# A change to a kernel

A Trainium2 kernel in Tile for eight cores. Each change is traced through the code before it is run; then its result is given, and at the end why.

## The inputs

From the reference program:

~~~python
kernel_name = 'mk_conv_seq_d2_conv_nchw512_r2_0c22c0'
~~~

The reference program's inputs, by name, type and shape, before any split over the cores:

~~~text
x: bfloat16 [4, 256, 32, 32]
L0_conv_Wb: bfloat16 [256, 256]
L0_conv_Wc: bfloat16 [256, 256]
L0_conv_Wd: bfloat16 [256, 256]
L0_conv_gamma: bfloat16 [1]
L1_conv_gamma: bfloat16 [256]
L1_conv_beta: bfloat16 [256]
L1_conv_wq: bfloat16 [256, 256]
L1_conv_bq: bfloat16 [256]
L1_conv_wk: bfloat16 [256, 256]
L1_conv_bk: bfloat16 [256]
L1_conv_wv: bfloat16 [256, 256]
L1_conv_bv: bfloat16 [256]
L1_conv_wp: bfloat16 [256, 256]
L1_conv_bp: bfloat16 [256]
~~~

## The kernel

This version passes the check below. Parts that the changes do not touch are left out, as marked.

~~~python
import contextlib
from concourse import bass, mybir
from concourse.libnrt import (
    PhysicalAddress,
    get_dma_mask_from_physical,
    logical_to_physical_core_id,
)
BF = mybir.dt.bfloat16
F32 = mybir.dt.float32
I32 = mybir.dt.int32
ACT = mybir.ActivationFunctionType
ALU = mybir.AluOpType
AX = mybir.AxisListType
ET = mybir.EngineType
P = 128
GROUPS = [list(range(8))]
CHUNKS = [(0, 128), (128, 128), (256, 128), (384, 128)]
NORM2_MAX = 480.0
RECIP_MIN, RECIP_MAX = 1e-30, 1e24
def input_shard_spec():
    return {"x": (("core_a", "core_b"), None, None, None)}
def _phys(arm, rank):
    lg = arm.logical - arm.logical % 8 + rank
    return logical_to_physical_core_id(lg, arm.node_id_4)
def _route(arm, rank):
    ph = _phys(arm, rank)
    pa = PhysicalAddress.from_phys(ph, node_id=arm.node_id_4)
    mask = get_dma_mask_from_physical(arm.pa.phys, pa.phys)
    return dict(pid=pa.pnc, routing_id=pa.rid, dma_engine_mask=mask)
def _incs(arm, ranks):
    return sum(
        bin(get_dma_mask_from_physical(_phys(arm, r), arm.pa.phys)).count("1")
        for r in ranks
    )
def kernel(tc, ins, outs):
# ... lines 36 to 38 left out
    Exp = ACT.Exp
# ... lines 40 to 42 left out
    with contextlib.ExitStack() as es:
        cst = es.enter_context(tc.tile_pool(name="cst", bufs=1))
        big = es.enter_context(tc.tile_pool(name="big", bufs=1))
        wk = es.enter_context(tc.tile_pool(name="wk", bufs=2))
        sm = es.enter_context(tc.tile_pool(name="sm", bufs=4))
        psb = es.enter_context(
            tc.tile_pool(name="psb", bufs=2, space=bass.MemoryType.PSUM)
        )
        psm = es.enter_context(
            tc.tile_pool(name="psm", bufs=4, space=bass.MemoryType.PSUM)
        )
        def mm(*a, **k):
            k.setdefault("skip_group_check", True)
            return pe.matmul(*a, **k)
        st_p = cst.tile([P, 4], F32, name="st_p")
        dTp = big.tile([P, 4, 257], BF, name="dTp")
        kp = big.tile([P, 2, 512], BF, name="kp")
        vp = big.tile([P, 4, 4, 65], BF, name="vp")
        fl8 = cst.tile([1, 8, 1], F32, name="fl8")
        gats = [
            [big.tile([P, 2, 2, 2, w], BF, name="gat%d%d" % (c, sd)) for sd in range(2)]
            for c, (n0, w) in enumerate(CHUNKS)
        ]
        fx1p = big.tile([P, 2, 512], BF, name="fx1p")
        fgat = big.tile([P, 8, 1024], BF, name="fgat")
        def wload(name, eng):
            t = big.tile([P, 2, 256], BF, name="n_" + name)
            eng.dma_start(
                out=t[:], in_=ins[name][:, :].rearrange("(t p) c -> p t c", p=P)
            )
            return t
# ... lines 74 to 78 left out
        xq = big.tile([P, 2, 512], BF, name="xq")
        xp = big.tile([P, 2, 512], BF, name="xp")
        def xload(t, c, peer):
            n0, w = CHUNKS[c]
            at = nc.sync.snap(2 * n0 + w - half * w if peer else half * w + 2 * n0)
            nc.sync.dma_start(out=t[:, :, n0 : n0 + w], in_=xv[:, :, bass.ds(at, w)])
# ... lines 85 to 92 left out
        wp = wload("L1_conv_wp", nc.sync)
        with contextlib.ExitStack() as es2:
# ... lines 95 to 108 left out
            wz = cst.tile([P, 512], BF, name="wz")
            dve.memset(wz[:], 0.0)
            avg = cst.tile([P, P], F32, name="avg")
            dve.memset(avg[:], 1.0 / P)
            ident = cst.tile([P, P], BF, name="ident")
# ... lines 114 to 118 left out
            g0b = cst.tile([P, 1], BF, name="g0b")
# ... lines 120 to 122 left out
            dT = big.tile([P, 4, 257], BF, name="dT")
            pool.memset(dT[:, :, 256:257], 1.0)
            grp = cst.tile([P, 16, 8], F32, name="grp")
# ... lines 126 to 134 left out
            vrow = cst.tile([12, P], BF, name="vrow")
# ... lines 136 to 140 left out
            ind = cst.tile([P, 2, 1], BF, name="ind")
# ... lines 142 to 144 left out
            oneb = cst.tile([P, 1], BF, name="oneb")
            pool.memset(oneb[:], 1.0)
            eps = cst.tile([P, 1], F32, name="eps")
            pool.memset(eps[:], 1e-5)
            ones = cst.tile([P, 1], F32, name="ones")
            pool.memset(ones[:], 1.0)
            v = big.tile([P, 4, 4, 65], BF, name="v")
            pool.memset(v[:, :, :, 64:65], 1.0)
            def spin(n):
                wps = psm.tile([P, 512], F32, name="wps", tag="m")
                for i in range(4 * n):
                    mm(wps[:, 0:P], wz[:, 0:P], wz[:, 0:P], start=True, stop=True)
            spin(6)
            def send_peer(dst, src, sem):
                for arm in tc.SwitchCoreId([ET.Pool], n=256):
                    cc.remote_dma(
                        dst, src, remote_sem=sem, **_route(arm, (arm.logical % 8) ^ 1)
                    )
            def copy(eng, o, i):
                (act.copy if eng is act else dve.tensor_copy)(out=o, in_=i)
            def wtrans(w, name, eng):
                ps = psm.tile([P, 2, 256], BF, name="ps_wt", tag="m")
                for ot in range(2):
                    for ct in range(2):
                        pe.transpose(
                            ps[:, ct, ot * P : (ot + 1) * P],
                            w[:, ot, ct * P : (ct + 1) * P],
                            ident[:],
                        )
                t = big.tile([P, 2, 256], BF, name="t_" + name)
                if eng is None:
                    return t, ps
                copy(eng, t[:], ps[:])
                return t
            a_sb = big.tile([P, 2, 256], BF, name="a_sb")
            for ct in range(2):
                aps = psm.tile([P, 256], F32, name="aps", tag="m")
# ... lines 182 to 187 left out
            z = big.tile([P, 2, 512], BF, name="z")
            def Z(hf, ea, eb):
                n = slice(256 * hf, 256 * hf + 256)
                zps = [psm.tile([P, 256], F32, name="zp", tag="m") for mt in range(2)]
                for ct in range(2):
                    for mt in range(2):
                        mm(
                            zps[mt][:], a_sb[:, ct, mt * P : (mt + 1) * P], xq[:, ct, n],
                            start=(ct == 0), stop=(ct == 1),
                        )
                for mt in range(2):
                    copy((ea, eb)[mt], z[:, mt, n], zps[mt][:])
            g0 = cst.tile([P, 1], F32, name="g0")
            dps = psm.tile([P, 2, 256], BF, name="dps", tag="m")
            wdT = big.tile([P, 2, 256], BF, name="wdT")
            def WDT():
                for ot in range(2):
                    for ct in range(2):
                        pe.transpose(
                            dps[:, ct, ot * P : (ot + 1) * P],
                            wd[:, ot, ct * P : (ct + 1) * P], ident[:],
                        )
            def WDT2():
                act.activation(out=wdT[:], in_=dps[:], func=ACT.Copy, scale=g0[:])
            def DT(jp, eng):
                dp = psm.tile([P, 2, 256], F32, name="dp", tag="m")
                for jj in range(2):
                    j = 2 * jp + jj
                    for ct in range(2):
                        mm(
                            dp[:, jj, :], xq[:, ct, j * P : (j + 1) * P], wdT[:, ct, :],
                            start=(ct == 0), stop=(ct == 1),
                        )
                copy(eng, dT[:, 2 * jp : 2 * jp + 2, 0:256], dp[:])
            x1 = big.tile([P, 2, 512], BF, name="x1")
            junk = big.tile([P, 2, P], BF, name="junk")
            sta = cst.tile([P, 4, 4], F32, name="sta")
            shift = cst.tile([P, 1], F32, name="shift")
            rs4 = cst.tile([P, 4], F32, name="rs4")
            ex, accL, ats, xas = {}, {}, {}, {}
            def FIRST():
                sh = psm.tile([P, P], F32, name="sh", tag="m")
                sp = psb.tile([P, 4, 256], F32, name="sp", tag="b")
                nmx = cst.tile([P, 1], F32, name="nmx0")
                def m1(ct):
                    mm(sh[:], xq[:, ct, 0:P], z[:, ct, 0:P], start=(ct == 0), stop=(ct == 1))
                def ms(j, ct):
                    mm(
                        sp[:, j, :], xq[:, ct, j * P : (j + 1) * P], z[:, ct, 0:256],
                        start=(ct == 0), stop=(ct == 1),
                    )
# ... lines 239 to 241 left out
                ms(0, 1)
                dve.reduce_max(out=nmx[:], in_=sh[:], axis=AX.X, negate=True)
                for j in (1, 2):
                    ms(j, 0)
                    ms(j, 1)
                sh2 = psm.tile([P, 1], F32, name="sh2", tag="m")
                mm(sh2[:], avg[:], nmx[:], start=True, stop=True)
                dve.tensor_copy(out=shift[:], in_=sh2[:])
                ms(3, 0)
                ms(3, 1)
                e = ex[0] = wk.tile([P, 1024], BF, name="ex")
                act.activation(
                    out=e[:], in_=sp[:].rearrange("p a b -> p (a b)"), func=Exp, bias=shift[:]
                )
            def L0S(s):
                e = ex[s] = wk.tile([P, 1024], BF, name="ex")
                sp = psb.tile([P, 1024], F32, name="sp", tag="b")
                for j in range(8 if s > 1 else 4):
# ... lines 260 to 262 left out
                    for ct in range(2):
                        mm(
                            sp[:, j * w : (j + 1) * w], xk[:, ct, j % 4 * P : (j % 4 + 1) * P],
                            z[:, ct, n0 : n0 + w], start=(ct == 0), stop=(ct == 1),
                        )
                act.activation(out=e[:], in_=sp[:], func=Exp, bias=shift[:])
            def L0PVT(i, mid=None):
                accL[i] = psm.tile([P, 257], F32, name="accL", tag="m")
                for j in range(8):
                    mm(
                        accL[i][:, 0:257], ex[i][:, j * P : (j + 1) * P],
                        (dT, dTp)[j // 4][:, j % 4, :], start=(j == 0), stop=(j == 7),
                    )
                    if mid and j == 5:
                        mid()
            def L0PV(s):
                hf, m0 = s // 2, 4 * (s % 2)
                d = (dT, dTp)[s % 2]
                for ii in range(2):
                    i = 2 * hf + ii
                    if m0 == 0:
                        accL[i] = psm.tile([P, 257], F32, name="accL", tag="m")
                    for jj in range(4):
                        mm(
                            accL[i][:], ex[s][:, 256 * jj + ii * P : 256 * jj + (ii + 1) * P],
                            d[:, jj, :], start=(m0 + jj == 0), stop=(m0 + jj == 7),
                        )
            def L0N2(i):
                dve.reciprocal(out=rs4[:, i : i + 1], in_=accL[i][:, 256:257])
                at = ats[i] = wk.tile([P, 256], BF, name="at")
                for ct in range(2):
                    act.activation(
                        out=at[:, ct * P : (ct + 1) * P], in_=accL[i][:, ct * P : (ct + 1) * P],
                        func=ACT.Copy, scale=rs4[:, i : i + 1],
                    )
            def L0N(i, eng):
                dve.reciprocal(out=rs4[:, i : i + 1], in_=accL[i][:, 256:257])
                at = ats[i] = wk.tile([P, 256], BF, name="at")
                if eng is act:
                    act.activation(
                        out=at[:], in_=accL[i][:, 0:256], func=ACT.Copy,
                        scale=rs4[:, i : i + 1],
                    )
                else:
                    dve.tensor_scalar(
                        out=at[:], in0=accL[i][:, 0:256], scalar1=rs4[:, i : i + 1],
                        scalar2=None, op0=ALU.mult,
                    )
            def L0T(i):
                n = slice(i * P, (i + 1) * P)
                tp = psm.tile([P, 2, P], BF, name="tpx", tag="m")
                for ct in range(2):
                    pe.transpose(tp[:, ct, :], ats[i][:, ct * P : (ct + 1) * P], ident[:])
                for ct in range(2):
                    dve.scalar_tensor_tensor(
                        out=x1[:, ct, n], in0=tp[:, ct, :], scalar=1.0, in1=xq[:, ct, n],
                        op0=ALU.mult, op1=ALU.add, accum_out=sta[:, ct, i : i + 1],
                    )
                for ct in range(2):
                    act.activation(
                        out=junk[:, ct, :], in_=x1[:, ct, n], func=ACT.Square,
                        accum_out=sta[:, 2 + ct, i : i + 1],
                    )
            def L0X(i, pl, tag):
                n = slice(i * P, (i + 1) * P)
                xas[i] = []
                for ct in range(2):
                    xa = pl.tile([P, P], F32, name="xa", tag=tag)
                    mm(xa[:], ident[:], xq[:, ct, n], start=True, stop=False)
                    xas[i].append(xa)
            def L0A(i, ct):
                xa = xas[i][ct]
                mm(xa[:], ats[i][:, ct * P : (ct + 1) * P], ident[:], start=False, stop=True)
                act.activation(
                    out=junk[:, ct, :], in_=xa[:], func=ACT.Square,
                    accum_out=sta[:, 2 + ct, i : i + 1],
                )
            def L0E(i):
                n = slice(i * P, (i + 1) * P)
                for ct in range(2):
                    if i == 3:
                        dve.tensor_copy(out=x1[:, ct, n], in_=xas[i][ct][:])
                    else:
                        dve.tensor_scalar(
                            out=x1[:, ct, n], in0=xas[i][ct][:], scalar1=1.0, scalar2=0.0,
                            op0=ALU.mult, op1=ALU.add, accum_out=sta[:, ct, i : i + 1],
                        )
            def L0SUM():
                for ct in range(2):
                    mm(
                        accL[2][:, ct : ct + 1], ats[3][:, ct * P : (ct + 1) * P], oneb[:],
                        start=True, stop=True,
                    )
                dve.tensor_tensor(
                    out=sta[:, 0:2, 3], in0=accL[2][:, 0:2], in1=xsum[:], op=ALU.add
                )
            WDT()
# ... lines 360 to 372 left out
            xsum = cst.tile([P, 2], F32, name="xsum")
            dve.tensor_reduce(out=xsum[:], in_=xq[:, :, 384:512], axis=AX.X, op=ALU.add)
            L0S(2)
            L0PV(1)
# ... lines 377 to 386 left out
            L0E(2)
            L0X(3, psb, "b")
            L0A(3, 0)
            L0A(3, 1)
            L0SUM()
            st_o = cst.tile([P, 4], F32, name="st_o")
            dve.tensor_reduce(out=st_o[:], in_=sta[:], axis=AX.X, op=ALU.add)
            send_peer(st_p[:], st_o[:], s_st)
            vps = psm.tile([P, 12], BF, name="vps", tag="m")
            pe.transpose(vps[:], vrow[:], ident[:12, :12])
            vec = cst.tile([P, 6, 2], F32, name="vec")
            dve.tensor_copy(out=vec[:].rearrange("p a b -> p (a b)"), in_=vps[:])
            GA, BE, BQ, BK, BV, BP = range(6)
            vecb = cst.tile([P, 6, 2], BF, name="vecb")
# ... lines 401 to 404 left out
            xg = big.tile([P, 2, 512], BF, name="xg")
            def XG(lo):
                for ct in range(2):
                    dve.tensor_scalar(
                        out=xg[:, ct, lo : lo + 256], in0=x1[:, ct, lo : lo + 256],
                        scalar1=vec[:, GA, ct : ct + 1], scalar2=None, op0=ALU.mult,
                    )
            L0E(3)
            wqT = wtrans(wq, "wq", act)
            wkT = wtrans(wkk, "wk", act)
            wvT = wtrans(wv, "wv", act)
            XG(0)
            XG(256)
            gps = psm.tile([P, 4], F32, name="gps", tag="m")
            grp2 = grp[:].rearrange("p a b -> p (a b)")
            mm(gps[:], grp2, st_o[:], start=True, stop=False)
            spin(2)
            cc.wait_inc(s_st, 16, acquire=[st_p[:]])
            mm(gps[:], grp2, st_p[:], start=False, stop=True)
            nvar = cst.tile([P, 2], F32, name="nvar")
            for ct in range(2):
                dve.tensor_scalar(
                    out=nvar[:, ct : ct + 1], in0=gps[:, ct : ct + 1],
                    scalar1=gps[:, ct : ct + 1], scalar2=gps[:, 2 + ct : 3 + ct],
                    op0=ALU.mult, op1=ALU.subtract,
                )
            mg = cst.tile([P, 2], F32, name="mg")
            dve.tensor_tensor(out=mg[:], in0=gps[:, 0:2], in1=vec[:, GA, :], op=ALU.mult)
            hn = big.tile([P, 2, 512], BF, name="hn")
            xc = big.tile([P, 2, 256], BF, name="xc")
            for ct in range(2):
                dve.tensor_scalar(
                    out=xc[:, ct, :], in0=xg[:, ct, 0:256], scalar1=mg[:, ct : ct + 1],
                    scalar2=None, op0=ALU.subtract,
                )
            lnv = cst.tile([P, 2], F32, name="lnv")
            act.activation(out=lnv[:], in_=nvar[:], func=ACT.Ln, bias=eps[:], scale=-1.0)
            rstd = cst.tile([P, 2], F32, name="rstd")
            act.activation(out=rstd[:], in_=lnv[:], func=Exp, scale=-0.5)
            bps = psm.tile([P, 3, 2], F32, name="bps", tag="m")
            bias = cst.tile([P, 4, 2], F32, name="bias")
            for s, w in ((0, wqT), (1, wkT), (2, wvT)):
                for ot in range(2):
                    for ct in range(2):
                        mm(
                            bps[:, s, ot : ot + 1], w[:, ct, ot * P : (ot + 1) * P],
                            vecb[:, BE, ct : ct + 1],
                            start=(s == 0 and ot == 0 and ct == 0), stop=True,
                        )
            dve.tensor_tensor(
                out=bias[:, 0:3, :], in0=bps[:, 0:3, :], in1=vec[:, BQ : BV + 1, :], op=ALU.add
            )
            bvb = cst.tile([P, 2], BF, name="bvb")
            wpT = wtrans(wp, "wp", act)
            spin(2)
            for ct in range(2):
                dve.tensor_scalar(
                    out=hn[:, ct, 0:256], in0=xc[:, ct, :], scalar1=rstd[:, ct : ct + 1],
                    scalar2=None, op0=ALU.mult,
                )
            for ct in range(2):
                dve.tensor_scalar(
                    out=hn[:, ct, 256:512], in0=xg[:, ct, 256:512], scalar1=mg[:, ct : ct + 1],
                    scalar2=rstd[:, ct : ct + 1], op0=ALU.subtract, op1=ALU.mult,
                )
            q = big.tile([P, 2, 512], BF, name="q")
            k = big.tile([P, 2, 512], BF, name="k")
            def proj(dst, w, b, hp, eng, lo=0, hi=512):
                pq = psm.tile([P, 512], F32, name="pq", tag="m")
                for ct in range(2):
                    mm(
                        pq[:, lo:hi], w[:, ct, hp * P : (hp + 1) * P], hn[:, ct, lo:hi],
                        start=(ct == 0), stop=(ct == 1),
                    )
                bb = bias[:, b, hp : hp + 1]
                if eng is act:
                    act.activation(
                        out=dst[:, hp, lo:hi], in_=pq[:, lo:hi], func=ACT.Identity, bias=bb
                    )
                else:
                    dve.tensor_scalar(
                        out=dst[:, hp, lo:hi], in0=pq[:, lo:hi], scalar1=bb, scalar2=None,
                        op0=ALU.add,
                    )
            def vproj(jp):
                pv = psm.tile([P, 2, 256], F32, name="pv", tag="m")
                for jj in range(2):
                    j = 2 * jp + jj
                    for ct in range(2):
                        mm(
                            pv[:, jj, :], hn[:, ct, j * P : (j + 1) * P], wvT[:, ct, :],
                            start=(ct == 0), stop=(ct == 1),
                        )
                dve.tensor_copy(
                    out=v[:, 2 * jp : 2 * jp + 2, :, 0:64],
                    in_=pv[:].rearrange("p a (h d) -> p a h d", h=4),
                )
            NC = len(CHUNKS)
            steps = [(0, 256, hp, 0, j0, 2) for hp in range(2) for j0 in (0, 2)]
            steps += [(n0, 128, hp, 1, 0, 4) for n0 in (0, 128) for hp in range(2)]
            steps += [(256, 128, hp, side, 0, 4) for side in range(2) for hp in range(2)]
            steps += [(384, 128, hp, side, 0, 4) for hp in range(2) for side in range(2)]
            pts = {}
            def S(t):
                n0, w, hp, side, j0, nj = steps[t]
                sp = psb.tile([P, 2, nj, w], F32, name="sp2", tag="b")
                ks = (k, kp)[side]
                for jj in range(nj):
                    j = j0 + jj
                    for h in range(2):
                        mm(
                            sp[:, h, jj, :],
                            ks[64 * h : 64 * h + 64, hp, j * P : (j + 1) * P],
                            q[64 * h : 64 * h + 64, hp, n0 : n0 + w],
                            start=True, stop=True,
                        )
                pt = pts[t] = wk.tile([P, 2, nj, w], BF, name="pt", tag="pt", bufs=7)
                act.activation(out=pt[:], in_=sp[:], func=Exp, scale=0.125)
            def acc_of(t, i):
                n0, w, hp, side, j0, nj = steps[t]
                c = n0 // P + i
                return c, hp if c == NC - 1 else 0
            users = {}
            for t, st in enumerate(steps):
                for i in range(st[1] // P):
                    users.setdefault(acc_of(t, i), []).append(t)
            accs = {}
            def PV(t):
                n0, w, hp, side, j0, nj = steps[t]
                vs = (v, vp)[side]
                for i in range(w // P):
                    key = acc_of(t, i)
                    split = key[0] == NC - 1
                    first, last = users[key][0] == t, users[key][-1] == t
                    if first:
                        accs[key] = psm.tile(
                            [P, 2 if split else 4, 65], F32, name="acc", tag="m"
                        )
                    for jj in range(nj):
                        for h in range(2):
                            mm(
                                accs[key][:, h if split else 2 * hp + h, :],
                                pts[t][:, h, jj, i * P : (i + 1) * P],
                                vs[:, j0 + jj, 2 * hp + h, :],
                                start=(first and jj == 0 and h == 0),
                                stop=(last and jj == nj - 1 and h == 1),
                            )
            at2s, ans = {}, {}
            def NORM(c, g=0):
                acc = accs[c, g]
                nh = 2 if c == NC - 1 else 4
                rc = sm.tile([P, nh, 1], F32, name="rc%d" % nh)
                dve.reciprocal(out=rc[:], in_=acc[:, :, 64:65])
                an = ans[c, g] = wk.tile([P, nh, 64], BF, name="an%d" % nh)
                dve.tensor_tensor(
                    out=an[:], in0=acc[:, :, 0:64],
                    in1=rc[:].to_broadcast([P, nh, 64]), op=ALU.mult,
                )
            def TR(c, g=0, eng=dve):
                an = ans[c, g][:].rearrange("p h d -> p (h d)")
                nt_ = 1 if c == NC - 1 else 2
                tp2 = psm.tile([P, nt_, P], BF, name="tp2", tag="m")
                for ct in range(nt_):
                    pe.transpose(tp2[:, ct, :], an[:, ct * P : (ct + 1) * P], ident[:])
                at2s[c, g] = wk.tile([P, nt_, P], BF, name="at2_%d" % nt_)
                copy(eng, at2s[c, g][:], tp2[:])
            def rsc(c):
                return gats[c][0][:, 0, :, 0, :]
            def PROJ(c, eng=dve):
                n0, w = CHUNKS[c]
                pr = psm.tile([P, 2, w], F32, name="pr", tag="m")
                if eng is act:
                    for ot in range(2):
                        mm(
                            pr[:, ot, :], ident[:], x1[:, ot, n0 : n0 + w],
                            start=(ot == 0), stop=False,
                        )
                for ot in range(2):
                    for ct in range(2):
                        mm(
                            pr[:, ot, :], wpT[:, ct, ot * P : (ot + 1) * P],
                            at2s[c, 0][:, ct, :],
                            start=(ot == 0 and ct == 0 and eng is dve), stop=(ct == 1),
                        )
                for ot in range(2):
                    if eng is act:
                        act.activation(
                            out=rsc(c)[:, ot, :], in_=pr[:, ot, :], func=ACT.Identity,
                            bias=bias[:, 3, ot : ot + 1],
                        )
                    else:
                        dve.scalar_tensor_tensor(
                            out=rsc(c)[:, ot, :], in0=pr[:, ot, :],
                            scalar=bias[:, 3, ot : ot + 1], in1=x1[:, ot, n0 : n0 + w],
                            op0=ALU.add, op1=ALU.add,
                        )
            prl = {}
            def PROJL(part):
                c = NC - 1
                n0, w = CHUNKS[c]
                for ot in range(2):
                    if part == 0:
                        prl[ot] = psb.tile([P, P], F32, name="prl", tag="b")
                        mm(
                            prl[ot][:], ident[:], x1[:, ot, n0 : n0 + w],
                            start=True, stop=False,
                        )
                    mm(
                        prl[ot][:], wpT[:, part, ot * P : (ot + 1) * P],
                        at2s[c, part][:, 0, :], start=False, stop=(part == 1),
                    )
                if part == 1:
                    act.activation(
                        out=rsc(c)[:, 0, :], in_=prl[0][:], func=ACT.Identity,
                        bias=bias[:, 3, 0:1],
                    )
                    dve.tensor_scalar(
                        out=rsc(c)[:, 1, :], in0=prl[1][:], scalar1=bias[:, 3, 1:2],
                        scalar2=None, op0=ALU.add,
                    )
            def SEND(c, sa, sb):
                n0, w = CHUNKS[c]
                lastc = c == NC - 1
                engs = [ET.Pool, ET.SP] + ([ET.Activation] if lastc else [])
                for arm in tc.SwitchCoreId(engs, n=256):
                    rank = arm.logical % 8
                    if rank:
                        to = _route(arm, 0)
                        cc.remote_dma_fused([
                            bass.RemoteDMATransfer(
                                dma_engine_mask=to["dma_engine_mask"],
                                pieces=[
                                    (
                                        [bass.Src(rsc(c)[:, t, :])],
                                        [bass.Dst(
                                            gats[c][rank // 4][:, rank // 2 % 2, t, rank % 2, :],
                                            rid=to["routing_id"], pnc=to["pid"],
                                            write_sem=(sa, sb)[rank // 4].sem,
                                        )],
                                    )
                                    for t in range(2)
                                ],
                            )
                        ], local_sem=s_loc)
                    else:
                        sides = ((0, sa, nc.sync), (1, sb, nc.sync))
                        if lastc:
                            sides = ((1, sb, nc.sync), (0, sa, act))
                        for sd, sem, eng in sides:
                            g = gats[c][sd]
                            cc.wait_inc(
                                sem, _incs(arm, range(4 * sd + 1 - sd, 4 * sd + 4)),
                                acquire=[g[:]] if sd else [g[:, 0, :, 1, :], g[:, 1]],
                            )
                            eng.dma_start(
                                out=ov2[:, 4 * sd : 4 * sd + 4, 2 * n0 : 2 * (n0 + w)],
                                in_=g[:].rearrange("p b t g n -> p (b t) (g n)"),
                            )
            def check_scores():
                nps = psm.tile([P, 16, 2], F32, name="nps", tag="m")
                for a in range(2):
                    for hp in range(2):
                        for i in range(4):
                            mm(
                                nps[:, 8 * a + 4 * hp + i, :],
                                sq[:, a, hp, i * P : (i + 1) * P],
                                ind[:].rearrange("p a b -> p (a b)"),
                                start=(a == 0 and hp == 0 and i == 0), stop=True,
                            )
                okt = cst.tile([P, 32], F32, name="okt")
                cnt = cst.tile([P, 2], F32, name="cnt")
                dve.tensor_scalar(
                    out=okt[:], in0=nps[:].rearrange("p a b -> p (a b)"),
                    scalar1=NORM2_MAX, scalar2=0.0, op0=ALU.is_le, op1=ALU.add,
                    accum_out=cnt[:, 0:1],
                )
                cl = cst.tile([P, 4], F32, name="cl")
# ... lines 682 to 685 left out
                ok4 = cst.tile([P, 4], F32, name="ok4")
                dve.scalar_tensor_tensor(
                    out=ok4[:], in0=cl[:], scalar=1.0, in1=rs4[:],
                    op0=ALU.mult, op1=ALU.is_equal, accum_out=cnt[:, 1:2],
                )
                return cnt
            def bias_p():
                bpp = psm.tile([P, 2], F32, name="bpp", tag="m")
                dve.tensor_copy(out=bvb[:], in_=bias[:, 2, :])
                for ot in range(2):
                    for ct in range(2):
                        mm(
                            bpp[:, ot : ot + 1], wpT[:, ct, ot * P : (ot + 1) * P],
                            bvb[:, ct : ct + 1], start=(ot == 0 and ct == 0), stop=True,
                        )
                dve.tensor_tensor(
                    out=bias[:, 3, :], in0=bpp[:], in1=vec[:, BP, :], op=ALU.add
                )
            def soft_rows(sp, scale):
                nm = sm.tile([P, 1], F32, name="f_nm")
                dve.reduce_max(out=nm[:], in_=sp[:], axis=AX.X, negate=True)
                nms = sm.tile([P, 1], F32, name="f_nms")
                dve.tensor_scalar(
                    out=nms[:], in0=nm[:], scalar1=scale, scalar2=None, op0=ALU.mult
                )
                pb = wk.tile([P, 1024], BF, name="f_pb")
                act.activation(out=pb[:], in_=sp[:], func=Exp, bias=nms[:], scale=scale)
                tp = psm.tile([P, 8, P], BF, name="f_tp", tag="m")
                for j in range(8):
                    pe.transpose(tp[:, j, :], pb[:, j * P : (j + 1) * P], ident[:])
                pT = wk.tile([P, 8, P], BF, name="f_pT")
                dve.tensor_copy(out=pT[:], in_=tp[:])
                return pT
            def turn(dst, src):
                tp = psm.tile([P, 2, P], BF, name="f_t2", tag="m")
                for ct in range(2):
                    pe.transpose(tp[:, ct, :], src[:, ct * P : (ct + 1) * P], ident[:])
                dve.tensor_copy(out=dst, in_=tp[:])
            def exact():
                fx1 = big.tile([P, 2, 512], BF, name="f_x1")
                with tc.For_i(0, 512, P) as i:
                    n = bass.ds(i, P)
                    sp = psb.tile([P, 1024], F32, name="f_sp", tag="b")
                    for mh, xk in ((0, xq), (1, xp)):
                        for ct in range(2):
                            mm(
                                sp[:, mh * 512 : (mh + 1) * 512], z[:, ct, n], xk[:, ct, :],
                                start=(ct == 0), stop=(ct == 1),
                            )
                    pT = soft_rows(sp, 1.0)
                    up = psm.tile([P, 257], F32, name="f_up", tag="m")
                    for j in range(8):
# ... lines 738 to 741 left out
                    rs = sm.tile([P, 1], F32, name="f_rs")
                    dve.reciprocal(out=rs[:], in_=up[:, 256:257])
                    at = wk.tile([P, 256], BF, name="f_at")
                    dve.tensor_scalar(
                        out=at[:], in0=up[:, 0:256], scalar1=rs[:], scalar2=None, op0=ALU.mult
                    )
                    a2 = wk.tile([P, 2, P], BF, name="f_a2")
                    turn(a2[:], at)
                    dve.tensor_tensor(out=fx1[:, :, n], in0=a2[:], in1=xq[:, :, n], op=ALU.add)
                send_peer(fx1p[:], fx1[:], s_st)
                cc.wait_inc(s_st, 16, acquire=[fx1p[:]])
                st = cst.tile([P, 2, 2, 6], F32, name="f_st")
                mv = cst.tile([P, 2, 2], F32, name="f_mv")
# ... lines 755 to 760 left out
                m2 = cst.tile([P, 2], F32, name="f_m2")
                dve.tensor_tensor(out=m2[:], in0=mv[:, :, 0], in1=mv[:, :, 0], op=ALU.mult)
                dve.tensor_tensor(out=mv[:, :, 1], in0=mv[:, :, 1], in1=m2[:], op=ALU.add)
                gp = psm.tile([P, 2, 2], F32, name="f_gp", tag="m")
                mm(
                    gp[:].rearrange("p a b -> p (a b)"), grp2,
                    mv[:].rearrange("p a b -> p (a b)"), start=True, stop=True,
                )
                gm = cst.tile([P, 2, 2], F32, name="f_gm")
                dve.tensor_scalar(
                    out=gm[:], in0=gp[:], scalar1=1024.0, scalar2=None, op0=ALU.mult
                )
                var = cst.tile([P, 2], F32, name="f_var")
                dve.tensor_tensor(out=var[:], in0=gm[:, :, 0], in1=gm[:, :, 0], op=ALU.mult)
                dve.tensor_tensor(out=var[:], in0=gm[:, :, 1], in1=var[:], op=ALU.subtract)
                ln = cst.tile([P, 2], F32, name="f_ln")
                act.activation(out=ln[:], in_=var[:], func=ACT.Ln, bias=eps[:])
                ga = cst.tile([P, 2], F32, name="f_ga")
                act.activation(out=ga[:], in_=ln[:], func=Exp, scale=-0.5)
                dve.tensor_tensor(out=ga[:], in0=ga[:], in1=vec[:, GA, :], op=ALU.mult)
                fh = big.tile([P, 2, 2, 512], BF, name="f_h")
                for hf, src in ((0, fx1), (1, fx1p)):
                    for ct in range(2):
                        dve.tensor_scalar(
                            out=fh[:, hf, ct, :], in0=src[:, ct, :],
                            scalar1=gm[:, ct, 0:1], scalar2=ga[:, ct : ct + 1],
                            op0=ALU.subtract, op1=ALU.mult,
                        )
                fq = big.tile([P, 2, 512], BF, name="f_q")
                fk = big.tile([P, 2, 2, 512], BF, name="f_k")
                fv = big.tile([P, 8, 4, 65], BF, name="f_v")
                pool.memset(fv[:, :, :, 64:65], 1.0)
                for hp in range(2):
                    for dst, w, b, hf in (
                        (fq[:, hp, :], wqT, 0, 0), (fk[:, hp, 0, :], wkT, 1, 0),
                        (fk[:, hp, 1, :], wkT, 1, 1),
                    ):
                        pq = psm.tile([P, 512], F32, name="f_pq", tag="m")
                        for ct in range(2):
                            mm(
                                pq[:], w[:, ct, hp * P : (hp + 1) * P], fh[:, hf, ct, :],
                                start=(ct == 0), stop=(ct == 1),
                            )
                        dve.tensor_scalar(
                            out=dst, in0=pq[:], scalar1=bias[:, b, hp : hp + 1],
                            scalar2=None, op0=ALU.add,
                        )
                for j in range(8):
                    pv = psm.tile([P, 256], F32, name="f_pv", tag="m")
# ... lines 810 to 817 left out
                res = big.tile([P, 2, 512], BF, name="f_res")
                qz = big.tile([P, 2, P], BF, name="f_qz")
                dve.memset(qz[:], 0.0)
                with tc.For_i(0, 512, P) as i:
                    n = bass.ds(i, P)
                    a2 = wk.tile([P, 2, P], BF, name="f_a3")
                    with tc.For_i(0, 2) as hp:
                        hs = bass.ds(hp, 1)
                        op = psm.tile([P, 2, 65], F32, name="f_op", tag="m")
                        for h in range(2):
                            hr = slice(64 * h, 64 * h + 64)
                            sp = psb.tile([P, 1024], F32, name="f_sp", tag="b")
                            dve.tensor_copy(out=qz[hr, h, :], in_=fq[hr, hs, n])
                            for hf in range(2):
                                mm(
                                    sp[:, hf * 512 : (hf + 1) * 512], qz[:, h, :],
                                    fk[:, hs, hf, :], start=True, stop=True,
                                )
                            pT = soft_rows(sp, 0.125)
                            for j in range(8):
                                mm(
                                    op[:, h, :], pT[:, j, :], fv[:, j, bass.ds(2 * hp + h, 1), :],
                                    start=(h == 0 and j == 0), stop=(j == 7),
                                )
                        rc = sm.tile([P, 2, 1], F32, name="f_rc")
                        dve.reciprocal(out=rc[:], in_=op[:, :, 64:65])
                        an = wk.tile([P, 2, 64], BF, name="f_an")
                        dve.tensor_tensor(
                            out=an[:], in0=op[:, :, 0:64], in1=rc[:].to_broadcast([P, 2, 64]),
                            op=ALU.mult,
                        )
                        tp = psm.tile([P, P], BF, name="f_t3", tag="m")
                        pe.transpose(tp[:], an[:].rearrange("p h d -> p (h d)"), ident[:])
                        dve.tensor_copy(out=a2[:, hs, :], in_=tp[:])
                    pr = psm.tile([P, 2, P], F32, name="f_pr", tag="m")
                    for ot in range(2):
                        for ct in range(2):
                            mm(
                                pr[:, ot, :], wpT[:, ct, ot * P : (ot + 1) * P], a2[:, ct, :],
                                start=(ot == 0 and ct == 0), stop=(ct == 1),
                            )
                    for ot in range(2):
                        dve.scalar_tensor_tensor(
                            out=res[:, ot, n], in0=pr[:, ot, :], scalar=bias[:, 3, ot : ot + 1],
                            in1=fx1[:, ot, n], op0=ALU.add, op1=ALU.add,
                        )
                for arm in tc.SwitchCoreId([ET.Pool], n=256):
# ... lines 865 to 879 left out
                                    out=ov[r // 2][:, :, a : a + w], in_=src[:, :, n0 : n0 + w]
                                )
            pqk = [psm.tile([P, 256], F32, name="pqk", tag="m") for i in range(2)]
            for ct in range(2):
                for i, w in ((0, wqT), (1, wkT)):
                    mm(
                        pqk[i][:], w[:, ct, 0:P], hn[:, ct, 0:256],
                        start=(ct == 0), stop=(ct == 1),
                    )
            act.activation(
                out=q[:, 0, 0:256], in_=pqk[0][:], func=ACT.Identity, bias=bias[:, 0, 0:1]
            )
            dve.tensor_scalar(
                out=k[:, 0, 0:256], in0=pqk[1][:], scalar1=bias[:, 1, 0:1], scalar2=None,
                op0=ALU.add,
            )
            proj(k, wkT, 1, 0, dve, 256, 512)
            send_peer(kp[:, 0, :], k[:, 0, :], s_k0)
            proj(q, wqT, 0, 1, dve, 0, 256)
            S(0)
            S(1)
            proj(k, wkT, 1, 1, dve, 0, 256)
            proj(k, wkT, 1, 1, dve, 256, 512)
            send_peer(kp[:, 1, :], k[:, 1, :], s_k1)
            S(2)
            vproj(0)
            S(3)
            vproj(1)
            send_peer(
                vp[:].rearrange("p a h d -> p (a h d)"),
                v[:].rearrange("p a h d -> p (a h d)"), s_v0,
            )
            cc.wait_inc(s_k0, 16, acquire=[kp[:, 0, :]])
            cc.wait_inc(s_k1, 16, acquire=[kp[:, 1, :]])
            cc.wait_inc(s_v0, 16, acquire=[vp[:]])
            S(4)
            PV(0)
            S(5)
            PV(1)
            sq = big.tile([P, 2, 2, 512], BF, name="sq")
            dve.tensor_tensor(out=sq[:, 1], in0=k[:], in1=k[:], op=ALU.mult)
            proj(q, wqT, 0, 0, dve, 256, 512)
            S(6)
            PV(2)
            proj(q, wqT, 0, 1, dve, 256, 512)
            S(7)
            PV(3)
            bias_p()
            dve.tensor_tensor(out=sq[:, 0], in0=q[:], in1=q[:], op=ALU.mult)
            S(8)
            PV(4)
            S(9)
            PV(5)
            NORM(0)
            PV(6)
            S(10)
            PV(7)
            NORM(1)
            TR(0)
            S(11)
            PV(8)
            S(12)
            PROJ(0)
            SEND(0, s_g[0], s_g[1])
            PV(9)
            S(13)
            TR(1)
            PV(10)
            S(14)
            PROJ(1)
            SEND(1, s_g[2], s_g[3])
            PV(11)
            NORM(2)
            S(15)
            PV(12)
            TR(2)
            PV(13)
            NORM(3, 0)
            PV(14)
            PROJ(2, act)
            SEND(2, s_g[4], s_g[5])
            PV(15)
            NORM(3, 1)
            TR(3, 0, act)
            TR(3, 1)
            PROJL(0)
            PROJL(1)
            SEND(3, s_g[6], s_g[7])
            cnt = check_scores()
            cps = psm.tile([1, 1], F32, name="cps", tag="m")
            mm(cps[:], cnt[:, 0:1], ones[:], start=True, stop=False)
            mm(cps[:], cnt[:, 1:2], ones[:], start=False, stop=True)
            fl = cst.tile([1, 1], F32, name="fl")
            dve.tensor_copy(out=fl[:], in_=cps[:])
# ... lines 974 to 977 left out
            for arm in tc.SwitchCoreId([ET.Pool], n=256):
                if arm.logical % 8:
                    cc.wait_inc(
                        s_loc,
                        NC * bin(_route(arm, 0)["dma_engine_mask"]).count("1"),
                        acquire_for_writing=[gats[c][sd][:] for c in range(NC) for sd in range(2)],
                        block_collective=True,
                    )
            tot = cst.tile([1, 1], F32, name="tot")
            dve.tensor_reduce(
                out=tot[:], in_=fl8[:].rearrange("p a b -> p (a b)"), axis=AX.X, op=ALU.add
            )
            bad = cst.tile([1, 1], I32, name="bad")
            dve.tensor_scalar(
                out=bad[:], in0=tot[:], scalar1=float(8 * P * 36), scalar2=None,
                op0=ALU.not_equal,
            )
# ... lines 995 to 1002 left out
~~~

## The check

Each version is built for the chip and then run in the instruction-level simulator with its race detector on. The run must end, and the outputs must be finite and agree with the reference within bounds. A version can fail by a data race, a semaphore race, a deadlock, NaN or inf, wrong values, a read of memory that it has not written, or a refusal by the build. The simulator fills memory that was never written with NaN and refuses most reads of bytes that still belong to an earlier tile. Tile gives a tile its slot at its first write; tiles of one tag take their slots in the order in which the code first writes them, while other ready work may be reordered; a deadlock over slots is found when the kernel is built.

## Change 1, to the kernel above

~~~diff
--- before.py
+++ after.py
@@ -417,17 +417,19 @@
             XG(256)
             gps = psm.tile([P, 4], F32, name="gps", tag="m")
             grp2 = grp[:].rearrange("p a b -> p (a b)")
+            gms = psm.tile([P, 2], F32, name="gms", tag="m")
             mm(gps[:], grp2, st_o[:], start=True, stop=False)
+            mm(gms[:], grp2, st_o[:, 0:2], start=True, stop=False)
             spin(2)
             cc.wait_inc(s_st, 16, acquire=[st_p[:]])
+            mm(gms[:], grp2, st_p[:, 0:2], start=False, stop=True)
             mm(gps[:], grp2, st_p[:], start=False, stop=True)
-            nvar = cst.tile([P, 2], F32, name="nvar")
-            for ct in range(2):
-                dve.tensor_scalar(
-                    out=nvar[:, ct : ct + 1], in0=gps[:, ct : ct + 1],
-                    scalar1=gps[:, ct : ct + 1], scalar2=gps[:, 2 + ct : 3 + ct],
-                    op0=ALU.mult, op1=ALU.subtract,
-                )
+            m2 = cst.tile([P, 2], F32, name="m2")
+            act.activation(out=m2[:], in_=gms[:], func=ACT.Square)
+            e2 = cst.tile([P, 2], F32, name="e2")
+            dve.tensor_scalar(
+                out=e2[:], in0=gps[:, 2:4], scalar1=1e-5, scalar2=None, op0=ALU.add
+            )
             mg = cst.tile([P, 2], F32, name="mg")
             dve.tensor_tensor(out=mg[:], in0=gps[:, 0:2], in1=vec[:, GA, :], op=ALU.mult)
             hn = big.tile([P, 2, 512], BF, name="hn")
@@ -438,7 +440,11 @@
                     scalar2=None, op0=ALU.subtract,
                 )
             lnv = cst.tile([P, 2], F32, name="lnv")
-            act.activation(out=lnv[:], in_=nvar[:], func=ACT.Ln, bias=eps[:], scale=-1.0)
+            for ct in range(2):
+                act.activation(
+                    out=lnv[:, ct : ct + 1], in_=m2[:, ct : ct + 1], func=ACT.Ln,
+                    bias=e2[:, ct : ct + 1], scale=-1.0,
+                )
             rstd = cst.tile([P, 2], F32, name="rstd")
             act.activation(out=rstd[:], in_=lnv[:], func=Exp, scale=-0.5)
             bps = psm.tile([P, 3, 2], F32, name="bps", tag="m")
@@ -455,13 +461,14 @@
                 out=bias[:, 0:3, :], in0=bps[:, 0:3, :], in1=vec[:, BQ : BV + 1, :], op=ALU.add
             )
             bvb = cst.tile([P, 2], BF, name="bvb")
-            wpT = wtrans(wp, "wp", act)
-            spin(2)
-            for ct in range(2):
-                dve.tensor_scalar(
-                    out=hn[:, ct, 0:256], in0=xc[:, ct, :], scalar1=rstd[:, ct : ct + 1],
-                    scalar2=None, op0=ALU.mult,
-                )
+            spin(1)
+            dve.tensor_scalar(
+                out=hn[:, 0, 0:256], in0=xc[:, 0, :], scalar1=rstd[:, 0:1],
+                scalar2=None, op0=ALU.mult,
+            )
+            act.activation(
+                out=hn[:, 1, 0:256], in_=xc[:, 1, :], func=ACT.Identity, scale=rstd[:, 1:2]
+            )
             for ct in range(2):
                 dve.tensor_scalar(
                     out=hn[:, ct, 256:512], in0=xg[:, ct, 256:512], scalar1=mg[:, ct : ct + 1],
@@ -500,7 +507,8 @@
                     in_=pv[:].rearrange("p a (h d) -> p a h d", h=4),
                 )
             NC = len(CHUNKS)
-            steps = [(0, 256, hp, 0, j0, 2) for hp in range(2) for j0 in (0, 2)]
+            steps = [(0, 256, 0, 0, j0, 1) for j0 in range(2)]
+            steps += [(0, 256, hp, 0, j0, 2) for hp, j0 in ((0, 2), (1, 0), (1, 2))]
             steps += [(n0, 128, hp, 1, 0, 4) for n0 in (0, 128) for hp in range(2)]
             steps += [(256, 128, hp, side, 0, 4) for side in range(2) for hp in range(2)]
             steps += [(384, 128, hp, side, 0, 4) for hp in range(2) for side in range(2)]
@@ -889,21 +897,24 @@
             act.activation(
                 out=q[:, 0, 0:256], in_=pqk[0][:], func=ACT.Identity, bias=bias[:, 0, 0:1]
             )
-            dve.tensor_scalar(
-                out=k[:, 0, 0:256], in0=pqk[1][:], scalar1=bias[:, 1, 0:1], scalar2=None,
-                op0=ALU.add,
-            )
+            for a in (0, P):
+                dve.tensor_scalar(
+                    out=k[:, 0, a : a + P], in0=pqk[1][:, a : a + P], scalar1=bias[:, 1, 0:1],
+                    scalar2=None, op0=ALU.add,
+                )
             proj(k, wkT, 1, 0, dve, 256, 512)
             send_peer(kp[:, 0, :], k[:, 0, :], s_k0)
             proj(q, wqT, 0, 1, dve, 0, 256)
             S(0)
             S(1)
+            S(2)
             proj(k, wkT, 1, 1, dve, 0, 256)
             proj(k, wkT, 1, 1, dve, 256, 512)
+            wpT = wtrans(wp, "wp", dve)
             send_peer(kp[:, 1, :], k[:, 1, :], s_k1)
-            S(2)
+            S(3)
             vproj(0)
-            S(3)
+            S(4)
             vproj(1)
             send_peer(
                 vp[:].rearrange("p a h d -> p (a h d)"),
@@ -912,53 +923,54 @@
             cc.wait_inc(s_k0, 16, acquire=[kp[:, 0, :]])
             cc.wait_inc(s_k1, 16, acquire=[kp[:, 1, :]])
             cc.wait_inc(s_v0, 16, acquire=[vp[:]])
-            S(4)
+            S(5)
             PV(0)
-            S(5)
             PV(1)
+            S(6)
+            PV(2)
             sq = big.tile([P, 2, 2, 512], BF, name="sq")
             dve.tensor_tensor(out=sq[:, 1], in0=k[:], in1=k[:], op=ALU.mult)
             proj(q, wqT, 0, 0, dve, 256, 512)
-            S(6)
-            PV(2)
-            proj(q, wqT, 0, 1, dve, 256, 512)
             S(7)
             PV(3)
+            proj(q, wqT, 0, 1, dve, 256, 512)
+            S(8)
+            PV(4)
             bias_p()
             dve.tensor_tensor(out=sq[:, 0], in0=q[:], in1=q[:], op=ALU.mult)
-            S(8)
-            PV(4)
             S(9)
             PV(5)
+            S(10)
+            PV(6)
             NORM(0)
-            PV(6)
-            S(10)
             PV(7)
+            S(11)
+            PV(8)
             NORM(1)
             TR(0)
-            S(11)
-            PV(8)
             S(12)
+            PV(9)
+            S(13)
             PROJ(0)
             SEND(0, s_g[0], s_g[1])
-            PV(9)
-            S(13)
-            TR(1)
             PV(10)
             S(14)
+            TR(1)
+            PV(11)
+            S(15)
+            PV(12)
+            NORM(2)
             PROJ(1)
             SEND(1, s_g[2], s_g[3])
-            PV(11)
-            NORM(2)
-            S(15)
-            PV(12)
+            S(16)
+            PV(13)
             TR(2)
-            PV(13)
+            PV(14)
             NORM(3, 0)
-            PV(14)
+            PV(15)
             PROJ(2, act)
             SEND(2, s_g[4], s_g[5])
-            PV(15)
+            PV(16)
             NORM(3, 1)
             TR(3, 0, act)
             TR(3, 1)
~~~

### Trace

1. The hunks, in diff order.
   - Norm hunk: adds `gms` (psm, tag "m", [P,2] F32) with two matmuls. Replaces `nvar` by `m2` (ACT, from PSUM) and `e2` (DVE, from PSUM).
   - `lnv` becomes two ACT calls with pointer bias `e2`.
   - `wtrans(wp)` leaves this place, `spin(2)` becomes `spin(1)`, and `hn[:,1,0:256]` moves to ACT.
   - `steps`: the first step splits in two with nj=1, giving 17 entries.
   - The copy of `pqk[1]` to `k` splits in two column halves.
   - Schedule: one extra `S`/`PV`, all indices shifted, `wpT` made after the k projections with `dve`, NORM/TR/PROJ positions moved. No semaphore line changes.

2. Norm values. Old: `nvar` = mean*mean - E2, then Ln(-nvar + eps). New: `m2` = mean², `e2` = E2 + 1e-5, then Ln(-m2 + e2), which is the same var + 1e-5. `gms` multiplies the same `grp2` by `st_o[:, 0:2]` and `st_p[:, 0:2]`, columns 0 and 1, which are what `gps[:, 0:2]` holds. The operands `m2[:, ct : ct + 1]` and `e2[:, ct : ct + 1]` are written for both columns before the reads. A per-partition pointer bias on ACT is an allowed form. Values agree.

3. Do `gms` and `gps` disturb each other's accumulation? Each is a separate tag "m" tile, padded to a bank, so start=True on `gms` clears only its own bank. `spin(2)` uses a third slot. ACT reads `gms` while DVE reads `gps`: different banks. The peer half is read after `cc.wait_inc(s_st, 16, acquire=[st_p[:]])`; both second matmuls stand below it.

4. Slots of tag "m" in this region, four in all: three `ps_wt`, then `gps`, `gms`, `wps`, `bps`, `wps`. `gps` ends at `mg`, `gms` at `m2`, and neither end needs an "m" tile later than the `wps` of `spin(2)`. With two slots held, `wps` and `bps` take the other two. No cycle.

5. `hn[:,1,0:256]` by ACT: `xc` bf16 in SBUF, scale pointer `rstd[:, 1:2]`, no bias given. ACTIVATE takes a pointer scale, and the Exp calls of `rstd` and `pt` and the Square calls already leave the bias out. `hn` has one writer per column range. Closed.

6. Does anything read `wpT` before its new place? Readers are PROJ, PROJL, `bias_p` and `exact`, all called or run after `wpT = wtrans(wp, "wp", dve)`. `bias_p()` comes after PV(4). The DVE copy is PSUM bf16 to SBUF bf16, a legal read.

7. The new `steps`, by index: 0 = (0,256,0,0,0,1); 1 = (0,256,0,0,1,1); 2 = (0,256,0,0,2,2); 3, 4 = hp 1 with j0 0, 2; 5, 6 = chunk 0 side 1; 7, 8 = chunk 1 side 1; 9–12 = chunk 2; 13, 14 = chunk 3 hp 0; 15, 16 = chunk 3 hp 1. Key blocks 0, 1, 2–3 cover all four of side 0.
   - Users of (0,0): 0–6; `NORM(0)` follows PV(6).
   - Users of (1,0): 0–4, 7, 8; `NORM(1)` follows PV(8).
   - Chunk 2 ends at PV(12), before `NORM(2)`. (3,0) ends at 14 and (3,1) at 16, each before its NORM.
   - The start flag falls once per accumulator, at PV(0), PV(9), PV(13), PV(15).

8. Buffers. `pt` has 7: S(0)..S(5) hold 6 before PV(0), and S(6) comes after PV(0) and PV(1), so at most 6 are held. `at2_2` has 2: TR(0), PROJ(0), TR(1), PROJ(1), TR(2), in order. `an4` has 2: NORM(2) follows TR(1). Accumulators 0 and 1 plus `pq` or `bpp` stay at or below 4 slots; acc 2 is written after NORM(0). No slot cycle.

9. Reads of `k` and `q`. S(0) reads k columns 0–127, S(1) reads 128–255 (the two DVE halves), and S(2) reads 256–511 from `proj(k, wkT, 1, 0, dve, 256, 512)`. S(3) reads hp 1 of `k`, columns 0–255, from `proj(k, wkT, 1, 1, dve, 0, 256)`. The two DVE halves and the PE writer of `pqk[1]` are ordered by tile dependencies.

10. PSUM layout in `S`: `sp = psb.tile([P, 2, nj, w], F32, name="sp2", tag="b")`. The head stride is nj*w*4 bytes.
    - Step 2: 2*256*4 = 2048, so head 0 is in the first bank and head 1 in the second.
    - Steps 5 and up: 4*128*4 = 2048, the same separation.
    - Steps 0 and 1: 1*256*4 = 1024. Head 0 takes bytes 0–1023 and head 1 bytes 1024–2047 of one slot. The slot is 4096 bytes from the two-bank tiles of that tag, so both heads are in the first bank.

11. Is sharing that bank harmless? Nothing accumulates, so the second start=True clearing bits loses nothing. The operands matter, however: `ks[64 * h : 64 * h + 64, ...]` and `q[64 * h : 64 * h + 64, ...]` put h=0 on array rows 0–63 and h=1 on rows 64–127. These are different row tiles, and each writes 128 output partitions, so all four quadrants.

12. Does anything order the two matmuls? They are adjacent on TensorE for h=0 and h=1, with no tile or engine between them. The Trainium skill's PSUM page states that different row tiles may not access one PSUM bank at the same time, that software must synchronise them, and that two such writes to one bank and quadrant raise the collision error at 4 or more fp32 columns. Here there are 256 columns each. The TensorE page says row-tiled matmuls overlap with starts about 4 ns apart; finishing in program order does not keep their writes apart in time. Dependencies between two TensorE instructions give only queue order, which does not cover row tiles. The suspicion stands for S(0), and again for S(1).

13. Elsewhere: `exact` pads `qz` with zeros and uses all 128 rows, so it has no row tiles. `PV`, `PROJ` and `spin` contract over 128 rows. Within steps 2–16 consecutive heads alternate banks. So steps 0 and 1 are the only places. FIRST, L0S and `check_scores` are partly left out, but the changed hunks do not enter them.

14. Weighing. Arithmetic, slots, indices and semaphores close. The one fault is the nj=1 layout, which places two row tiles' concurrent writes in one PSUM bank with nothing between them. It is met at the first attention score step on every core. Forecast: a PSUM bank conflict reported at S(0). The remaining doubt is whether the checker models row-tile overlap between two TensorE writes.

Verdict before the run: it fails with a data race (chance of passing: 17 in 100).

### Result

The version failed with a data race.

~~~text
concourse.bass_interp.WorkerRaceCondition: Worker process crashed during simulation: 7 (exit code 1), 8 (exit code 1)
Worker 7 raised bass_rust.PsumBankConflict: PSUM bank conflict (core 6): PE WRITE(sp2_1307) and the earlier PE WRITE(sp2_1307) both use PSUM bank 0, partitions 0-31, and nothing orders them: the earlier instruction is PE instruction #385 and engine PE is only synchronized with PE instructions through #375. PSUM collision: two Tensor Engine matmuls from different row tiles (stationary operands at SBUF partitions 0 and 64, tiling mode 64x128) write the same PSUM bank quadrant (partitions 0-127 and 0-127) without ordering. The PE array runs different row tiles of one tiling mode concurrently; on  [cut]
Prior Instruction I-1308 :  PE Matmult wait:S[Activation_88]>=29 out=[dt.float32@sp2_1307_set:[[512, 128], [1, 256]]] in=[dt.bfloat16@q_1031_set:[[1024, 64], [1, 256]], dt.bfloat16@k_1032_set:[[1024, 64], [1, 128]]] start_tensor_calc=True stop_tensor_calc=True tile_size=(64, 128) tile_position=(0, 0) ldweights=False  layer=timed_kernel
Current Instruction I-1309 :  PE Matmult out=[dt.float32@sp2_1307_set+256:[[512, 128], [1, 256]]] in=[dt.bfloat16@q_1031_set+65536:[[1024, 64], [1, 256]], dt.bfloat16@k_1032_set+65536:[[1024, 64], [1, 128]]] start_tensor_calc=True stop_tensor_calc=True tile_size=(64, 128) tile_position=(64, 0) ldweights=False  update:S[PE_88]+=2 layer=timed_kernel
Prior Instruction Traceback:
File "kernel.py", line 908, in kernel
S(0)
File "kernel.py", line 523, in S
mm(
File "kernel.py", line 56, in mm
return pe.matmul(*a, **k)
~~~

## Trying a fix

Steps 10 to 12 found it: at S(0), PE I-1308 (tile_position (0, 0)) and I-1309 ((64, 0), output `sp2_1307` +256) write bank 0 unordered. The `sp2` head stride must be 512 floats for `nj` = 1; laying out the tile in `S` mends S(1) too.

~~~diff
--- before.py
+++ after.py
@@ -516,5 +516,5 @@
             def S(t):
                 n0, w, hp, side, j0, nj = steps[t]
-                sp = psb.tile([P, 2, nj, w], F32, name="sp2", tag="b")
+                sp = psb.tile([P, 2, 512 // w, w], F32, name="sp2", tag="b")
                 ks = (k, kp)[side]
                 for jj in range(nj):
@@ -528,5 +528,5 @@
                         )
                 pt = pts[t] = wk.tile([P, 2, nj, w], BF, name="pt", tag="pt", bufs=7)
-                act.activation(out=pt[:], in_=sp[:], func=Exp, scale=0.125)
+                act.activation(out=pt[:], in_=sp[:, :, 0:nj, :], func=Exp, scale=0.125)
             def acc_of(t, i):
                 n0, w, hp, side, j0, nj = steps[t]
~~~

Every `sp2` tile now has 2048 bytes per head, so the row tiles write different banks. The slot of tag "b" is already 4096 bytes, so PSUM does not grow. The Exp reads only the `nj` written blocks, so no NaN enters `pt`, and steps 2 to 16 keep their shape. What remains is a second fault behind this one, in the reordered schedule or the norm values; the trace closed both, so a pass is likely. Chance of passing: 90 in 100.

The patched version passed the check.

The run confirms that the new layout of `sp2` removes the reported conflict, and the check reports nothing else; the patched version was not run on a chip. The patch cures the fault: it adds no wait, keeps the two `nj` = 1 steps and lets the row tiles overlap. It gives up only half of each bank in those steps. The printed code shows no other place to mend. No run tested the remaining hunks alone.

## Why change 1 failed

The rule is in the message and on the Trainium skill's PSUM page: different row tiles of one tiling mode run concurrently and may not write the same bank and quadrant unordered. Before the change `nj * w` was always 512 (2 by 256, or 4 by 128), so the head stride was a whole bank. A chip would be harmed: the skill page gives error 1004 for such writes at 4 or more fp32 columns.

The trace in hindsight. The forecast was right and named the real cause; steps 10 to 12 decided it and hold. The result settles the doubt in step 14: the checker does model row-tile overlap between two TensorE writes. The patched version keeps the norm, buffer and schedule changes of steps 2 to 9 and passes, which supports their closings. No deciding step used the left-out lines.

To carry over. When a change alters a block count or width that sizes a PSUM tile, recompute the byte stride between outputs of matmuls whose operands start at different row partitions. Two such writes from different row tiles of one tiling mode that touch the same quadrant need different banks (or an ordering), even when neither accumulates.
